# A change to a kernel

A Trainium2 kernel in raw Bass. Each change is traced through the code before it is run; then its result is given, and at the end why.

## The inputs

From the reference program:

~~~python
kernel_name = 'mk_adj_ffn_d1_adj_r2_6ab273'
~~~

The reference program's inputs, by name, type and shape:

~~~text
x: float32 [1354, 256]
adj: float32 [1354, 1354]
L0_gnn_Wq: float32 [256, 256]
L0_gnn_bq: float32 [256]
L0_gnn_Wk: float32 [256, 256]
L0_gnn_bk: float32 [256]
L0_gnn_Wv: float32 [256, 256]
L0_gnn_bv: float32 [256]
L0_ffn_router_w: float32 [256, 8]
L0_ffn_w1: float32 [8, 256, 1024]
L0_ffn_b1: float32 [8, 1024]
L0_ffn_w2: float32 [8, 1024, 256]
L0_ffn_b2: float32 [8, 256]
L0_ffn_gamma: float32 [8, 256]
L0_ffn_beta: float32 [8, 256]
~~~

## The kernel

This version passes the check below. Parts that the changes do not touch are left out, as marked.

~~~python
from contextlib import ExitStack
import numpy as np
import concourse.bass as bass
from concourse import mybir
F32 = mybir.dt.float32
I32 = mybir.dt.int32
F32R = mybir.dt.float32r
U32 = mybir.dt.uint32
BF16 = mybir.dt.bfloat16
ALU = mybir.AluOpType
ACT = mybir.ActivationFunctionType
AX = mybir.AxisListType
P = 128
BANK = 512
LN_EPS = 1e-5
EXPERT_EPS = 1e-6
LEAST = -3.0e38
def block_kernel(nc, x, adj, wqT, wkT, wvT, bias_cols, bv, router_w, w1, b1, w2, norm_rows, out):
    N, D = x.shape
    E, _, F = w1.shape
    K = 2
    T = (N + P - 1) // P
    TAIL = N - (T - 1) * P
    NP = T * P
    DC = D // P
    FC = F // P
    HB = F // BANK
    SLOT_TILES = (K * N + E * (P - 1)) // P
    TK = T * K
    PARTS = 3
    TELL = SLOT_TILES + SLOT_TILES % 2
    ROUTE_STEPS = [(t, min(t + 3, T)) for t in range(0, T, 3)]
    KEY_BANKS = [(b, min(BANK, N - b)) for b in range(0, N, BANK)]
    CHUNKS_PER_BANK = BANK // P
    QK_SCALE = float(D) ** -0.5 / 2
    xf_dram = nc.dram_tensor("xf_rows", (N, D), F32, kind="Internal").ap()
    sum_dram = nc.dram_tensor("sum_rows", (N + P, D), F32, kind="Internal").ap()
    with ExitStack() as ctx:
        arena_at = -(-nc.sbuf_base // 32) * 32
        ctx.enter_context(nc.sbuf_tensor("arena", [P, (nc.sbuf_usable_end - arena_at) // 64 * 64 // 4], F32))
        end = [arena_at]
        start_of = {}
        def place(name, shape, dt=F32, over=None):
            size = -(-int(np.prod(shape[1:])) * (2 if dt == BF16 else 4) // 32) * 32
            if over is None:
                at = end[0]
                end[0] += size
                assert end[0] <= nc.sbuf_usable_end, (name, end[0] - nc.sbuf_usable_end)
            else:
                base, skip = over if isinstance(over, tuple) else (over, 0)
                at = start_of[base] + skip
            start_of[name] = at
            start_of[name + " end"] = at + size
            return nc.alloc_sbuf_tensor_at(name, list(shape), dt, offset=at)
        def chain(base, things):
            made, last = [], base
            for name, shape, dt in things:
                made.append(place(name, shape, dt, over=last))
                last = name + " end"
            return made
        def sem(name):
            return ctx.enter_context(nc.semaphore(name))
        psum = ctx.enter_context(nc.psum_tensor("psum", [P, 8, BANK], F32))
        w2_sb = place("w2_sb", [P, E, FC, D])
        norm_sb = place("norm_sb", [P, E, 3, D])
        x_res = place("x_res", [P, T, D])
        qT = place("qT", [P, DC, NP])
        k_hi = place("k_hi", [P, DC, NP], F32R)
        k_lo = place("k_lo", [P, DC, NP], F32R)
        v_hi = place("v_hi", [P, T, D], F32R)
        v_lo = place("v_lo", [P, T, D], F32R)
        adj_sb = place("adj_sb", [P, 2, N])
# ... lines 73 to 82 left out
        router = place("router", [P, DC, E])
        xn, xnT = chain("prob", [("xn", [P, D], F32), ("xnT", [P, 2, DC, P], F32)])
        assert start_of["xnT end"] <= start_of["prob end"]
        b1_rows, before, ones, member = chain("wqkv", [
            ("b1_rows", [E, F], F32),
            ("before", [P, P], BF16),
            ("ones", [P, P], BF16), ("member", [P, T, E], BF16)])
        assert start_of["member end"] <= start_of["wqkv end"]
        b1_tiles = place("b1_tiles", [P, SLOT_TILES, FC], over="bv_rows")
        assert start_of["b1_tiles end"] <= start_of["bv_rows end"]
        stats = place("stats", [P, 6])
        moments = place("moments", [P, 2])
# ... lines 95 to 105 left out
        row_sum = place("row_sum", [P, 1])
        row_inv = place("row_inv", [P, 1])
        top = place("top", [P, 8])
        top_at = place("top_at", [P, 8], U32)
        best = place("best", [P, T, K])
        best_at = place("best_at", [P, T, K])
        held_dve = place("held_dve", [P, 1])
        held_pool = place("held_pool", [P, 1])
        ident = place("ident", [P, P])
        col = place("col", [P, P])
        part = place("part", [P, 1])
        tile_no = place("tile_no", [P, TELL])
        token_no = place("token_no", [P, T])
        spare = place("spare", [P, 1])
        tile_edges = place("tile_edges", [P, T])
        expert_no = place("expert_no", [P, E])
        order = place("order", [P, E, E])
        lower = place("lower", [P, E, E])
        tile_expert_i = place("tile_expert_i", [P, SLOT_TILES], I32)
        expert_hot = place("expert_hot", [E, SLOT_TILES])
        slot_row = place("slot_row", [P, SLOT_TILES], I32)
        slot_token = place("slot_token", [P, SLOT_TILES], I32)
        slot_gate = place("slot_gate", [P, SLOT_TILES])
        row_now = [place(f"row_now_{u}", [P, 1], I32) for u in range(2)]
        token_now = [place(f"token_now_{u}", [P, 1], I32) for u in range(2)]
        (row_hot, blk_hot, hot, slot_base, slot_pick, slot_f, slot_i, slot_low_i,
         slot_blk_i, slot_low, slot_blk, tile_cmp, tiles_of, start_cmp, block_start, expert_cmp, tile_expert,
         blk_is, slot_tmp, gate_tmp, gates, gate_hi, gate_lo) = chain("qT", [
            ("row_hot", [P, TK, P], F32R),
            ("blk_hot", [P, TK, PARTS, TELL], F32R),
            ("hot", [P, T, K, E], F32), ("slot_base", [P, T, E], F32),
            ("slot_pick", [P, TK, E], F32), ("slot_f", [P, TK], F32), ("slot_i", [P, TK], I32),
            ("slot_low_i", [P, TK], I32), ("slot_blk_i", [P, TK], I32), ("slot_low", [P, TK], F32),
            ("slot_blk", [P, TK], F32), ("tile_cmp", [P, E, T], F32), ("tiles_of", [P, E], F32),
            ("start_cmp", [P, E, E], F32), ("block_start", [P, E], F32),
            ("expert_cmp", [P, SLOT_TILES, E - 1], F32), ("tile_expert", [P, SLOT_TILES], F32),
            ("blk_is", [P, TK, TELL], F32), ("slot_tmp", [P, SLOT_TILES], F32),
            ("gate_tmp", [P, 3, T], F32), ("gates", [P, T, K], F32), ("gate_hi", [P, TK], F32R),
            ("gate_lo", [P, TK], F32)])
        assert start_of["gate_lo end"] <= start_of["v_hi"]
        XB_RING = 4
        x_slot, xT_slot, xb_slot, y_sum, y_mid, y_out = chain("x_res", [
            ("x_slot", [P, 2, D], F32), ("xT_slot", [P, DC, P], F32), ("xb_slot", [P, XB_RING, D], F32),
            ("y_sum", [P, D], F32), ("y_mid", [P, D], F32), ("y_out", [P, 2, D], F32)])
        assert start_of["y_out end"] <= start_of["qT"]
        hT_sb, h_hi_even, h_hi_odd, h_lo_even, h_lo_odd = chain("qT", [
            ("hT_sb", [P, F], F32), ("h_hi_even", [P, FC, P], F32R), ("h_hi_odd", [P, FC, P], F32R),
            ("h_lo_even", [P, FC, P], F32R), ("h_lo_odd", [P, FC, P], F32R)])
        assert start_of["h_lo_odd end"] <= start_of["v_hi"]
        w1_now, w2_hi_even, w2_hi_odd, w2_lo_even, w2_lo_odd = chain("v_hi", [
            ("w1_now", [P, 2, DC, F], F32), ("w2_hi_even", [P, FC, D], F32R), ("w2_hi_odd", [P, FC, D], F32R),
            ("w2_lo_even", [P, FC, D], F32R), ("w2_lo_odd", [P, FC, D], F32R)])
        assert start_of["w2_lo_odd end"] <= start_of["pT_lo end"]
        h_hi, h_lo = (h_hi_even, h_hi_odd), (h_lo_even, h_lo_odd)
        w2_hi, w2_lo = (w2_hi_even, w2_hi_odd), (w2_lo_even, w2_lo_odd)
# ... lines 161 to 204 left out
        xf_ready = sem("xf_ready")
        xfT_done = sem("xfT_done")
        xfT_ready = sem("xfT_ready")
        logits_done = sem("logits_done")
        logit_ready = sem("logit_ready")
        best_ready = sem("best_ready")
        gap_ready = sem("gap_ready")
        gap_exp = sem("gap_exp")
        member_ready = sem("member_ready")
        rank_done = sem("rank_done")
        hot_ready = sem("hot_ready")
        expert_hot_ready = sem("expert_hot_ready")
        experts_ready = sem("experts_ready")
        b1_done = sem("b1_done")
        b1_ready = sem("b1_ready")
        slots_done = sem("slots_done")
        slots_ready = sem("slots_ready")
        token_ready = sem("token_ready")
        xb_ready = sem("xb_ready")
        xT_done = sem("xT_done")
        xT_ready = sem("xT_ready")
        h_done = sem("h_done")
        w2_hi_ready = sem("w2_hi_ready")
        w2_ready = sem("w2_ready")
        h_hi_ready = sem("h_hi_ready")
# ... lines 230 to 243 left out
        relu_step = sem("relu_step")
        pool_step = sem("pool_step")
        block = ctx.enter_context(nc.Block())
        PT_PARTS = []
# ... lines 248 to 252 left out
        PT_BANKS = len(PT_PARTS)
        def turned(bank, at, a, b, rows):
            return psum[0:rows, 3 + bank, at:at + (b - a) * P]
        def chunks(tensor, a, b, rows):
            return tensor[0:rows, a:b, :].rearrange("p j n -> p (j n)")
        def row(a):
            return a.rearrange("p a d -> p (a d)")
        @block.sync
        def _(sp):
# ... lines 262 to 266 left out
            sp.dma_start(bias_qk[:], bias_cols).then_inc(small_loaded, 16)
            sp.dma_start(bv_rows[:, :], bv.rearrange("(a d) -> a d", a=1).broadcast_to((P, D)))\
                .then_inc(small_loaded, 16)
            sp.dma_start(router[:, :, :], router_w.rearrange("(c p) e -> p c e", p=P)).then_inc(small_loaded, 16)
# ... lines 271 to 279 left out
            sp.dma_start(norm_sb[:].rearrange("p e a d -> p (e a d)"), norm_rows.rearrange("(o e) a d -> o (e a d)", o=1)
                         .broadcast_to((P, E * 3 * D))).then_inc(norm_loaded, 16)
            sp.wait_ge(q_done, T)
            sp.dma_start(b1_rows[:], b1).then_inc(b1_loaded, 16)
            def store_tile(t, rows):
                sp.wait_ge(x1_ready, t + 1)
                sp.dma_start(sum_dram[bass.ds(t * P, rows), :], row(x_res[0:rows, bass.ds(t, 1), :]))\
                    .then_inc(x1_stored, 16)
                sp.wait_ge(xf_ready, t + 1)
                sp.dma_start(xf_dram[bass.ds(t * P, rows), :], xf_now[0:rows, :]).then_inc(xf_stored, 16)
            def load_adj(t, u, rows):
                sp.wait_ge(p_ready, t - 1)
                sp.dma_start(adj_sb[0:rows, u, :], adj[bass.ds(t * P, rows), :]).then_inc(adj_loaded[u], 16)
            assert E == T - 3
            with sp.Fori(0, T - 4, 2) as i:
                for u in range(2):
                    load_adj(i + u + 2, u, P)
                    store_tile(i + u, P)
            load_adj(T - 1, (T - 1) % 2, TAIL)
            sp.dma_start(sum_dram[N:N + P, :], x_res[:, 0, :]).then_inc(x1_stored, 16)
            for t in range(T - 3, T):
                store_tile(t, TAIL if t == T - 1 else P)
            def load_w1(i, u):
                e = sp.value_load(tile_expert_i[0:1, bass.ds(i, 1)], min_val=0, max_val=E - 1)
                sp.dma_start(w1_now[:, u:u + 1], w1[bass.ds(e, 1)].rearrange("a (c p) f -> p a c f", p=P))\
                    .then_inc(w1_loaded[u], 16)
            sp.wait_ge(experts_ready, 1)
            sp.wait_ge(pv_done, T)
            load_w1(0, 0)
            load_w1(1, 1)
            sp.wait_ge(h_done, HB)
            load_w1(2, 0)
            with sp.Fori(2, SLOT_TILES - 2, 2) as i:
                for u in range(2):
                    sp.wait_ge(h_done, HB * (i + u))
                    load_w1(i + u + 1, 1 - u)
            sp.wait_ge(sum_added, 16 * SLOT_TILES)
            sp.dma_start(out, sum_dram[0:N, :]).then_inc(out_stored, 16)
            sp.wait_ge(out_stored, 16)
        @block.tensor
        def _(pe):
            def keep_busy(n):
                for _ in range(n):
                    pe.matmul(psum[:, 7, :], ident[:], ident[:].unsqueeze(1).broadcast_to((P, BANK // P, P)),
                              start=True, stop=True)
            pe.wait_ge(consts, 1)
            keep_busy(2)
            def turn_xn(t):
                pe.wait_ge(xn_ready, t + 1)
                for c in range(DC):
                    m = pe.transpose(psum[:, 0, c * P:(c + 1) * P], xn[:, c * P:(c + 1) * P], ident[:])
                m.then_inc(xnT_done, 1)
            def project(t, u):
                pe.wait_ge(xnT_ready, t + 1)
                for w, bank, done in ((1, 1 + u, kv_done), (0, 3 + u, q_done)):
                    if w == 1:
                        for c in range(DC):
                            pe.matmul(psum[:, bank, D:2 * D], xnT[:, u, c, :], wqkv[:, 2, c, :],
                                      start=(c == 0), stop=(c == DC - 1))
                    for o in range(DC):
                        for c in range(DC):
                            m = pe.matmul(psum[:, bank, o * P:(o + 1) * P], wqkv[:, w, c, o * P:(o + 1) * P],
                                          xnT[:, u, c, :], start=(c == 0), stop=(c == DC - 1))
                    m.then_inc(done, 1)
# ... lines 344 to 363 left out
            def scores(t):
                pe.wait_ge(q_ready, t + 1)
                for b, (k0, kn) in enumerate(KEY_BANKS):
                    for c in range(DC):
                        for j, (q, k) in enumerate(((q_hi, k_hi), (q_hi, k_lo), (q_lo, k_hi))):
                            m = pe.matmul(psum[:, b, 0:kn], q[:, c, :], k[:, c, k0:k0 + kn],
                                          start=(c == 0 and j == 0), stop=(c == DC - 1 and j == 2))
                m.then_inc(s_done, 1)
            def turn_probs(t):
                pe.wait_ge(p_ready, t + 1)
                for j in range(T):
                    rows = min(P, N - j * P)
                    a = j % CHUNKS_PER_BANK * P
                    m = pe.transpose(psum[0:rows, 3 + j // CHUNKS_PER_BANK, a:a + P],
                                     prob[:, j * P:j * P + rows], ident[:])
                m.then_inc(pT_done, 1)
            def weigh(p, v, b, first=False, last=False):
                m = None
                for j in range(b * CHUNKS_PER_BANK, min(T, (b + 1) * CHUNKS_PER_BANK)):
                    rows = min(P, N - j * P)
                    m = pe.matmul(psum[:, 6, 0:D], p[0:rows, j, :], v[0:rows, j, :],
                                  start=(first and j == 0), stop=(last and j == T - 1))
                return m
            def weigh_high(t):
                for b in range(PT_BANKS):
                    pe.wait_ge(pT_hi_ready, PT_BANKS * t + b + 1)
                    weigh(pT_hi, v_hi, b, first=True)
                    weigh(pT_hi, v_lo, b)
            def weigh_low(t):
                for b in range(PT_BANKS):
                    pe.wait_ge(pT_lo_ready, PT_BANKS * t + b + 1)
                    m = weigh(pT_lo, v_hi, b, last=True)
                m.then_inc(pv_done, 1)
            def turn_xf(t):
                pe.wait_ge(xf_ready, t + 1)
                for c in range(DC):
                    m = pe.transpose(psum[:, 7, c * P:(c + 1) * P], xf_now[:, c * P:(c + 1) * P], ident[:])
                m.then_inc(xfT_done, 1)
            def logits(t):
                pe.wait_ge(xfT_ready, t + 1)
                for c in range(DC):
                    m = pe.matmul(psum[:, 7, D:D + E], xfT[:, c, :], router[:, c, :],
                                  start=(c == 0), stop=(c == DC - 1))
                m.then_inc(logits_done, 1)
# ... lines 408 to 457 left out
            m.then_inc(slots_done, 1)
            pe.wait_ge(expert_hot_ready, 1)
            pe.wait_ge(b1_loaded, 16)
            for c in range(FC):
# ... lines 462 to 464 left out
            def turn_x(i, u):
                pe.wait_ge(x_gathered[u], 8 * (i - u) + 16)
                for c in range(DC):
                    m = pe.transpose(psum[:, 5, c * P:(c + 1) * P], x_slot[:, u, c * P:(c + 1) * P], ident[:])
                m.then_inc(xT_done, 1)
            def layer1(i, u):
                pe.wait_ge(xT_ready, i + 1)
                pe.wait_ge(w1_loaded[u], 8 * (i - u) + 16)
                for b in range(HB):
                    for f in range(CHUNKS_PER_BANK):
                        at = (b * CHUNKS_PER_BANK + f) * P
                        for c in range(DC):
                            m = pe.matmul(psum[:, 2 * u + b, f * P:(f + 1) * P], w1_now[:, u, c, at:at + P],
                                          xT_slot[:, c, :], start=(c == 0), stop=(c == DC - 1))
                    m.then_inc(h_done, 1)
            def layer2(i, u):
                pe.wait_ge(w2_ready, i + 1)
                pe.wait_ge(h_ready, HB * i + HB)
                for c in range(FC):
                    for j, (h, w) in enumerate(((h_hi, w2_hi), (h_hi, w2_lo), (h_lo, w2_hi))):
                        m = pe.matmul(psum[:, 4 + 2 * u, 0:D], h[u][:, c, :], w[u][:, c, :],
                                      start=(c == 0 and j == 0), stop=(c == FC - 1 and j == 2))
                m.then_inc(z_done, 1)
# ... lines 488 to 506 left out
        def _(dve):
            def hold():
                dve.memset(held_dve[:], 0.0)
            dve.memset(x_res[64:P, T - 1, :], 0.0).then_inc(pad_zeroed, 1)
            dve.memset(minus_half[:], -0.5).then_inc(dve_setup, 1)
            dve.wait_ge(iotas, 1)
            dve.tensor_scalar(ident[:], col[:], part[:, 0:1], None, ALU.is_equal).then_inc(consts, 1)
            def find_moments(t):
                dve.bn_stats(stats[:], row(x_res[:, bass.ds(t, 1), :])).then_inc(moment_step, 1)
                dve.wait_ge(moment_step, 2 * t + 1)
                hold()
                dve.bn_aggr(moments[:], stats[:]).then_inc(moment_step, 1)
                dve.wait_ge(moment_step, 2 * t + 2)
                dve.tensor_scalar(mean[:, bass.ds(t, 1)], moments[:, 0:1], 1.0, None, ALU.mult)
                dve.tensor_scalar(var_eps[:, bass.ds(t, 1)], moments[:, 1:2], LN_EPS, None, ALU.add)\
                    .then_inc(moments_ready, 1)
            def normalise(t):
                dve.wait_ge(rstd_ready, t + 1)
                dve.tensor_scalar(xn[:], row(x_res[:, bass.ds(t, 1), :]), mean[:, bass.ds(t, 1)],
                                  rstd[:, bass.ds(t, 1)], ALU.subtract, ALU.mult).then_inc(xn_ready, 1)
            def take_kv(t):
                kv = psum[:, bass.ds(1 + t % 2, 1), :]
                dve.wait_ge(kv_hi_ready, t + 1)
                for o in range(DC):
                    at = bass.ds(t * P, P)
                    dve.scalar_tensor_tensor(k_lo[:, o, at], row(kv[:, :, o * P:(o + 1) * P]), bias_qk[:, 1, o:o + 1],
                                             k_hi[:, o, at].bitcast(F32), ALU.add, ALU.subtract)
                m = dve.scalar_tensor_tensor(v_lo[:, bass.ds(t, 1), :], kv[:, :, D:2 * D], 1.0,
                                         v_hi[:, bass.ds(t, 1), :].bitcast(F32), ALU.mult, ALU.subtract)
                m.then_inc(kv_ready, 1)
            def take_q(t):
                dve.wait_ge(q_hi_ready, t + 1)
                dve.scalar_tensor_tensor(q_lo[:], qT[:, :, bass.ds(t * P, P)], 1.0, q_hi[:].bitcast(F32),
                                         ALU.mult, ALU.subtract).then_inc(q_ready, 1)
            dve.wait_ge(x0_loaded, 16)
            find_moments(0)
# ... lines 543 to 548 left out
            dve.wait_ge(small_loaded, 48)
            dve.tensor_scalar(q_bias[:], bias_qk[:, 0], QK_SCALE, None, ALU.mult).then_inc(q_bias_ready, 1)
            dve.wait_ge(xnT_done, 2)
            normalise(2)
# ... lines 553 to 568 left out
            dve.memset(ones[:], 1.0)
            dve.tensor_scalar(before[:], col[:], part[:, 0:1], None, ALU.is_gt)
            def take_scores(t, u):
                dve.wait_ge(adj_loaded[u], 8 * (t - u) + 16)
                dve.wait_ge(s_done, t + 1)
                hold()
                dve.tensor_tensor_reduce(adj_sb[:, u, :], psum[:, 0:len(KEY_BANKS), :]
                                         .rearrange("p b n -> p (b n)")[:, 0:N], adj_sb[:, u, :], 2.0, LEAST,
                                         ALU.add, ALU.max, row_max[:]).then_inc(softmax_step, 1)
                dve.wait_ge(softmax_step, t + 1)
                dve.tensor_scalar(neg_max[:], row_max[:], -1.0, None, ALU.mult).then_inc(max_ready, 1)
            def take_probs(t):
                for b, parts in enumerate(PT_PARTS):
                    dve.wait_ge(pT_hi_ready, PT_BANKS * t + b + 1)
                    for bank, at, c0, c1, rows in parts:
                        m = dve.tensor_tensor(chunks(pT_lo, c0, c1, rows), turned(bank, at, c0, c1, rows),
                                              chunks(pT_hi, c0, c1, rows).bitcast(F32), ALU.subtract)
                    m.then_inc(pT_lo_ready, 1)
                dve.reciprocal(row_inv[:], row_sum[:]).then_inc(inv_ready, 1)
            def take_logit(t):
                dve.wait_ge(logits_done, t + 1)
                hold()
                dve.max(top[:], psum[:, 7, D:D + E]).then_inc(top_step, 1)
                dve.wait_ge(top_step, t + 1)
                hold()
                dve.max_index(top_at[:], top[:], psum[:, 7, D:D + E]).then_inc(logit_ready, 1)
                dve.wait_ge(logit_ready, t + 1)
                dve.tensor_scalar(best[:, bass.ds(t, 1), :], top[:, 0:K].unsqueeze(1), 1.0, None, ALU.mult)
                dve.tensor_scalar(best_at[:, bass.ds(t, 1), :], top_at[:, 0:K].unsqueeze(1), 1.0, None, ALU.mult)\
                    .then_inc(best_ready, 1)
            def add_attention(t):
                xt = row(x_res[:, bass.ds(t, 1), :])
                dve.wait_ge(pv_done, t + 1)
                dve.wait_ge(inv_ready, t + 1)
                dve.scalar_tensor_tensor(xt, psum[:, 6, 0:D], row_inv[:, 0:1], xt, ALU.mult, ALU.add)\
                    .then_inc(x1_ready, 1)
                dve.wait_ge(x1_ready, t + 1)
# ... lines 606 to 610 left out
                dve.wait_ge(finish_step, 2 * t + 2)
                dve.tensor_scalar(var2[:], moments2[:, 1:2], LN_EPS, None, ALU.add).then_inc(moments2_ready, 1)
            def norm_x(t, first=False):
                if not first:
                    dve.wait_ge(xfT_done, t)
                    dve.wait_ge(xf_stored, 16 * t)
                dve.wait_ge(rstd2_ready, t + 1)
                dve.tensor_scalar(xf_now[:], row(x_res[:, bass.ds(t, 1), :]), moments2[:, 0:1], rstd2[:, 0:1],
                                  ALU.subtract, ALU.mult).then_inc(xf_ready, 1)
            def attend(t, u, first=False):
                add_attention(t - 1)
                take_probs(t)
                norm_x(t - 1, first)
                take_scores(t + 1, 1 - u)
# ... lines 625 to 629 left out
            take_q(2)
            attend(1, 1, first=True)
            take_q(3)
            take_logit(0)
# ... lines 634 to 649 left out
            take_logit(T - 1)
            steps = [0]
            def link(ins):
                steps[0] += 1
                ins.then_inc(route_step, 1)
                dve.wait_ge(route_step, steps[0])
            dve.wait_ge(best_ready, T)
            dve.wait_ge(routing_consts, 1)
            link(dve.tensor_tensor(hot[:].rearrange("p t k e -> p (t k) e"),
                                   expert_no[:].unsqueeze(1).broadcast_to((P, TK, E)),
                                   best_at[:].rearrange("p t k -> p (t k)").unsqueeze(2).broadcast_to((P, TK, E)),
                                   ALU.is_equal))
            dve.tensor_tensor(member[:], hot[:, :, 0, :], hot[:, :, 1, :], ALU.add).then_inc(member_ready, 1)
            dve.tensor_tensor(gate_tmp[:, 0], best[:, :, 1], best[:, :, 0], ALU.subtract).then_inc(gap_ready, 1)
            dve.wait_ge(gap_exp, 1)
            link(dve.tensor_scalar(gate_tmp[:, 2], gate_tmp[:, 1], 1.0, None, ALU.add))
            link(dve.reciprocal(gates[:, :, 0], gate_tmp[:, 2]))
            link(dve.tensor_tensor(gates[:, :, 1], gate_tmp[:, 1], gates[:, :, 0], ALU.mult))
            gate_flat = gates[:].rearrange("p t k -> p (t k)")
            link(dve.tensor_copy(gate_hi[:], gate_flat))
            dve.tensor_tensor(gate_lo[:], gate_flat, gate_hi[:].bitcast(F32), ALU.subtract)
            dve.wait_ge(rank_done, 1)
            counts = psum[:, 0, T * E:T * E + E].unsqueeze(2).broadcast_to((P, E, T))
            link(dve.tensor_tensor(tile_cmp[:], counts, tile_edges[:].unsqueeze(1).broadcast_to((P, E, T)), ALU.is_gt))
            link(dve.tensor_reduce(tiles_of[:], tile_cmp[:], AX.X, ALU.add))
            link(dve.tensor_tensor(start_cmp[:], lower[:], tiles_of[:].unsqueeze(1).broadcast_to((P, E, E)), ALU.mult))
            link(dve.tensor_reduce(block_start[:], start_cmp[:], AX.X, ALU.add))
            link(dve.tensor_tensor(expert_cmp[:], tile_no[:, 0:SLOT_TILES].unsqueeze(2)
                                   .broadcast_to((P, SLOT_TILES, E - 1)),
                                   block_start[:, 1:E].unsqueeze(1).broadcast_to((P, SLOT_TILES, E - 1)),
                                   ALU.is_ge))
            link(dve.tensor_reduce(tile_expert[:], expert_cmp[:], AX.X, ALU.add))
            dve.tensor_scalar(expert_hot[:], tile_expert[0:E, :], part[0:E, 0:1], None, ALU.is_equal)\
                .then_inc(expert_hot_ready, 1)
            dve.tensor_copy(tile_expert_i[:], tile_expert[:]).then_inc(experts_ready, 1)
            link(dve.scalar_tensor_tensor(slot_base[:], block_start[:].unsqueeze(1).broadcast_to((P, T, E)), float(P),
                                          psum[:, 0, 0:T * E].rearrange("p (t e) -> p t e", e=E),
                                          ALU.mult, ALU.add))
            for k in range(K):
                m = dve.tensor_tensor(slot_pick[:].rearrange("p (t k) e -> p t k e", k=K)[:, :, k, :],
                                      hot[:, :, k, :], slot_base[:], ALU.mult)
            link(m)
            link(dve.tensor_reduce(slot_f[:], slot_pick[:], AX.X, ALU.add))
            link(dve.tensor_copy(slot_i[:], slot_f[:]))
            dve.tensor_scalar(slot_low_i[:], slot_i[:], P - 1, None, ALU.bitwise_and)
            link(dve.tensor_scalar(slot_blk_i[:], slot_i[:], P.bit_length() - 1, None, ALU.logical_shift_right))
            dve.tensor_copy(slot_low[:], slot_low_i[:])
            link(dve.tensor_copy(slot_blk[:], slot_blk_i[:]))
            for t0, t1 in ROUTE_STEPS:
                a0, a1 = t0 * K, t1 * K
                shape = (P, a1 - a0, TELL)
                link(dve.tensor_tensor(blk_is[:, a0:a1], tile_no[:].unsqueeze(1).broadcast_to(shape),
                                       slot_blk[:, a0:a1].unsqueeze(2).broadcast_to(shape), ALU.is_equal))
                for k in range(K):
                    dve.tensor_tensor(blk_hot[:].rearrange("p (t k) c s -> p t k c s", k=K)[:, t0:t1, k, 0],
                                      blk_is[:].rearrange("p (t k) s -> p t k s", k=K)[:, t0:t1, k],
                                      token_no[:, t0:t1].unsqueeze(2).broadcast_to((P, t1 - t0, TELL)), ALU.mult)
                dve.tensor_tensor(blk_hot[:, a0:a1, 1], blk_is[:, a0:a1],
                                  gate_hi[:, a0:a1].bitcast(F32).unsqueeze(2).broadcast_to(shape), ALU.mult)
                dve.tensor_tensor(blk_hot[:, a0:a1, 2], blk_is[:, a0:a1],
                                  gate_lo[:, a0:a1].unsqueeze(2).broadcast_to(shape), ALU.mult)
                dve.tensor_tensor(row_hot[:, a0:a1], col[:].unsqueeze(1).broadcast_to((P, a1 - a0, P)),
                                  slot_low[:, a0:a1].unsqueeze(2).broadcast_to((P, a1 - a0, P)), ALU.is_equal)\
                    .then_inc(hot_ready, 1)
            dve.wait_ge(slots_done, 1)
            found = psum[:, 1, 0:SLOT_TILES]
            dve.tensor_scalar(slot_token[:], found, -1.0, 0.0, ALU.add, ALU.max).then_inc(slots_ready, 1)
            link(dve.tensor_scalar(slot_tmp[:], found, 0.0, spare[:, 0:1], ALU.is_equal, ALU.mult))
            dve.scalar_tensor_tensor(slot_row[:], found, -1.0, slot_tmp[:], ALU.add, ALU.max)
            dve.tensor_reduce(slot_gate[:], psum[:, 1, TELL:3 * TELL].rearrange("p (c s) -> p s c", c=2)
                              [:, 0:SLOT_TILES, :], AX.X, ALU.add).then_inc(slots_ready, 1)
            def expert_of(i):
                return dve.value_load(tile_expert_i[0:1, bass.ds(i, 1)], min_val=0, max_val=E - 1)
            def find_y_moments(i, u, e):
                dve.wait_ge(xb_ready, i + 1)
                dve.wait_ge(z_done, i + 1)
                dve.tensor_tensor(y_sum[:], psum[:, 4 + 2 * u, 0:D], row(xb_slot[:, bass.ds(i % XB_RING, 1), :]), ALU.add)\
                    .then_inc(z_read, 1)
                dve.wait_ge(z_read, i + 1)
# ... lines 729 to 732 left out
                dve.wait_ge(y_step, 4 * i + 2)
                dve.tensor_scalar(var2[:], moments2[:, 1:2], EXPERT_EPS, None, ALU.add).then_inc(y_moments, 1)
                dve.scalar_tensor_tensor(y_mid[:], y_sum[:], moments2[:, 0:1],
                                         row(norm_sb[:, bass.ds(e, 1), 1, :]),
                                         ALU.subtract, ALU.mult).then_inc(y_step, 1)
            def finish_y(i, u, e):
                dve.wait_ge(y_step, 4 * i + 3)
                dve.wait_ge(y_rstd, i + 1)
                dve.scalar_tensor_tensor(y_mid[:], y_mid[:], rstd2[:, 0:1],
                                         row(norm_sb[:, bass.ds(e, 1), 2, :]),
                                         ALU.mult, ALU.add).then_inc(y_step, 1)
                dve.wait_ge(y_step, 4 * i + 4)
                dve.tensor_scalar(y_out[:, u], y_mid[:], slot_gate[:, bass.ds(i, 1)], None, ALU.mult)\
                    .then_inc(y_ready, 1)
            dve.wait_ge(b1_done, 1)
            dve.tensor_copy(b1_tiles[:].rearrange("p i c -> p c i"),
                            psum[:, 2, 0:FC * SLOT_TILES].rearrange("p (c i) -> p c i", c=FC)).then_inc(b1_ready, 1)
            def split_w2(i, u, e, b):
                if b == 0:
                    dve.wait_ge(w2_hi_ready, i + 1)
                cs = slice(b * CHUNKS_PER_BANK, (b + 1) * CHUNKS_PER_BANK)
                m = dve.tensor_tensor(w2_lo[u][:, cs, :].rearrange("p c d -> p (c d)"),
                                      w2_sb[:, bass.ds(e, 1), cs, :].rearrange("p e c d -> p (e c d)"),
                                      w2_hi[u][:, cs, :].rearrange("p c d -> p (c d)").bitcast(F32), ALU.subtract)
                if b == HB - 1:
                    m.then_inc(w2_ready, 1)
            def split_h(i, u, b):
                dve.wait_ge(h_hi_ready, HB * i + b + 1)
                at = slice(b * BANK, (b + 1) * BANK)
                dve.tensor_tensor(h_lo[u][:].rearrange("p c n -> p (c n)")[:, at], hT_sb[:, at],
                                  h_hi[u][:].rearrange("p c n -> p (c n)")[:, at].bitcast(F32), ALU.subtract)\
                    .then_inc(h_ready, 1)
            def step(i, u, finish=True, first=False, last=False):
                e = expert_of(i)
                if finish:
                    e_before = expert_of(i - 2)
                    find_y_moments(i - 2, u, e_before)
                split_w2(i, u, e, 0)
                if finish and not last:
                    if not first:
                        dve.wait_ge(sum_added, 16 * i - 48)
                    finish_y(i - 2, u, e_before)
                split_h(i, u, 0)
                split_w2(i, u, e, 1)
                split_h(i, u, 1)
                if last:
                    dve.wait_ge(sum_added, 16 * i - 48)
                    finish_y(i - 2, u, e_before)
            dve.wait_ge(norm_loaded, 16)
            step(0, 0, finish=False)
            step(1, 1, finish=False)
            step(2, 0, first=True)
            step(3, 1, first=True)
            with dve.Fori(4, SLOT_TILES - 2, 2) as i:
                step(i, 0)
                step(i + 1, 1)
            last = SLOT_TILES - 1
            step(last, 0, last=True)
            for i in (last - 1, last):
                e = expert_of(i)
                find_y_moments(i, i % 2, e)
                dve.wait_ge(sum_added, 16 * (i - 1))
                finish_y(i, i % 2, e)
        @block.scalar
        def _(act):
            def take_xnT(t, u):
                act.wait_ge(xnT_done, t + 1)
                act.activation(xnT[:, u].rearrange("p c n -> p (c n)"), psum[:, 0, 0:D], ACT.Copy)\
                    .then_inc(xnT_ready, 1)
            def take_kv(t, u):
                act.wait_ge(kv_done, t + 1)
                act.activation(v_hi[:, bass.ds(t, 1), :], psum[:, 1 + u:2 + u, D:2 * D], ACT.Copy)
                for o in range(DC):
                    m = act.activation(k_hi[:, o, bass.ds(t * P, P)], psum[:, 1 + u, o * P:(o + 1) * P],
                                       ACT.Identity, bias=bias_qk[:, 1, o:o + 1])
                m.then_inc(kv_hi_ready, 1)
            def take_queries(t, u):
                act.wait_ge(q_done, t + 1)
                for o in range(DC):
                    m = act.activation(qT[:, o, bass.ds(t * P, P)], psum[:, 3 + u, o * P:(o + 1) * P],
                                       ACT.Identity, bias=q_bias[:, o:o + 1], scale=QK_SCALE)
                m.then_inc(qT_ready, 1)
# ... lines 815 to 829 left out
            act.wait_ge(qT_ready, 1)
            act.activation(q_hi[:], qT[:, :, 0:P], ACT.Copy).then_inc(q_hi_ready, 1)
            take_queries(T - 2, 1)
            take_kv(T - 1, 0)
            take_queries(T - 1, 0)
            def take_q(t):
                act.activation(q_hi[:], qT[:, :, bass.ds(t * P, P)], ACT.Copy).then_inc(q_hi_ready, 1)
            def exponentials(t, u):
                act.wait_ge(max_ready, t + 1)
                act.activation(prob[:], adj_sb[:, u, :], ACT.Exp, bias=neg_max[:, 0:1], accum_out=row_sum[:, 0:1])\
                    .then_inc(p_ready, 1)
            def take_probs(t):
                act.wait_ge(pT_done, t + 1)
                for parts in PT_PARTS:
                    for bank, at, c0, c1, rows in parts:
                        m = act.activation(chunks(pT_hi, c0, c1, rows), turned(bank, at, c0, c1, rows), ACT.Copy)
                    m.then_inc(pT_hi_ready, 1)
            def take_xfT(t):
                act.wait_ge(xfT_done, t + 1)
                act.activation(xfT[:].rearrange("p c n -> p (c n)"), psum[:, 7, 0:D], ACT.Copy)\
                    .then_inc(xfT_ready, 1)
            def attend(t, u, next_q=True):
                take_probs(t)
                if next_q:
                    act.wait_ge(s_done, t + 2)
                    take_q(t + 2)
                take_xfT(t - 1)
                act.wait_ge(inv_ready, t + 1)
                exponentials(t + 1, 1 - u)
# ... lines 859 to 874 left out
            act.wait_ge(gap_ready, 1)
            act.activation(gate_tmp[:, 1], gate_tmp[:, 0], ACT.Exp).then_inc(gap_exp, 1)
            act.wait_ge(experts_ready, 1)
            act.wait_ge(pv_done, T)
            act.wait_ge(w2_loaded, 16 * E)
            def expert_of(i):
                return act.value_load(tile_expert_i[0:1, bass.ds(i, 1)], min_val=0, max_val=E - 1)
            def split_w2(i, u):
                e = expert_of(i)
                act.activation(w2_hi[u][:], w2_sb[:, bass.ds(e, 1)].rearrange("p e c d -> p (e c) d"), ACT.Copy)\
                    .then_inc(w2_hi_ready, 1)
            def take_xT(i):
                act.wait_ge(xT_done, i + 1)
                act.activation(xT_slot[:].rearrange("p c n -> p (c n)"), psum[:, 5, 0:D], ACT.Copy)\
                    .then_inc(xT_ready, 1)
            def take_h(i, u, b):
                act.wait_ge(h_done, HB * i + b + 1)
                bias = row(b1_tiles[:, bass.ds(i, 1), :])
                for f in range(CHUNKS_PER_BANK):
                    c = b * CHUNKS_PER_BANK + f
                    m = act.activation(hT_sb[:, c * P:(c + 1) * P], psum[:, 2 * u + b, f * P:(f + 1) * P],
                                       ACT.Relu, bias=bias[:, c:c + 1])
                m.then_inc(relu_step, 1)
            def split_h(i, u, b):
                act.wait_ge(relu_step, HB * i + b + 1)
                at = slice(b * BANK, (b + 1) * BANK)
                act.activation(h_hi[u][:].rearrange("p c n -> p (c n)")[:, at], hT_sb[:, at], ACT.Copy)\
                    .then_inc(h_hi_ready, 1)
            def step(i, u, first=False, last=False):
                if not (first and i < 2):
                    act.wait_ge(z_done, i - 1)
                if not (first and i == 0):
                    split_w2(i, u)
                    act.wait_ge(h_ready, HB * i)
                take_h(i, u, 0)
                split_h(i, u, 0)
                if first:
                    take_xT(i + 1)
                take_h(i, u, 1)
                if not (first or last):
                    take_xT(i + 1)
                split_h(i, u, 1)
            assert HB == 2 and SLOT_TILES % 2 == 1
            split_w2(0, 0)
            act.wait_ge(slots_ready, 2)
            take_xT(0)
            act.wait_ge(b1_ready, 1)
            step(0, 0, first=True)
            step(1, 1, first=True)
            with act.Fori(2, SLOT_TILES - 2, 2) as i:
                step(i, 0)
                step(i + 1, 1)
            step(SLOT_TILES - 1, 0, last=True)
        @block.gpsimd
        def _(pool):
            def hold():
                pool.tensor_tensor(held_pool[:], minus_half[:, 0:1], minus_half[:, 0:1], ALU.mult)
            def iota(tensor, pattern, base, per_partition):
                return pool.iota(tensor[:], pattern, base=base, channel_multiplier=per_partition,
                                 allow_small_or_imprecise_dtypes=True)
            iota(col, [[1, P]], 0, 0)
            iota(part, [[1, 1]], 0, 1).then_inc(iotas, 1)
            pool.wait_ge(dve_setup, 1)
            with pool.Fori(0, T) as t:
                pool.wait_ge(moments_ready, t + 1)
                pool.tensor_tensor(rstd[:, bass.ds(t, 1)], var_eps[:, bass.ds(t, 1)], minus_half[:, bass.ds(t, 1)],
                                   ALU.pow).then_inc(rstd_ready, 1)
            iota(token_no, [[P, T]], 1, 1)
            iota(spare, [[1, 1]], N, 1)
            iota(tile_no, [[1, TELL]], 0, 0)
            iota(tile_edges, [[P, T]], 0, 0)
            iota(expert_no, [[1, E]], 0, 0)
            iota(order, [[1, E], [-1, E]], 0, 0).then_inc(pool_step, 1)
            pool.wait_ge(pool_step, 1)
            pool.tensor_scalar(lower[:], order[:], 0.0, None, ALU.is_gt).then_inc(routing_consts, 1)
            pool.wait_ge(small_loaded, 48)
            with pool.Fori(0, T) as t:
                pool.wait_ge(xn_ready, t + 1)
                pool.tensor_tensor(x_res[:, bass.ds(t, 1), :], x_res[:, bass.ds(t, 1), :],
                                   bv_rows[:].unsqueeze(1), ALU.add).then_inc(bv_added, 1)
            def rsqrt(t, ready, done):
                pool.wait_ge(ready, t + 1)
                pool.tensor_tensor(rstd2[:], var2[:], minus_half[:, 0:1], ALU.pow).then_inc(done, 1)
            with pool.Fori(0, T) as t:
                rsqrt(t, moments2_ready, rstd2_ready)
            def gather(i, u, first=False):
                tokens = slot_token[:, i:i + 1] if first else token_now[u][:, 0:1]
                if not first:
                    pool.tensor_copy(token_now[u][:], slot_token[:, bass.ds(i, 1)]).then_inc(token_ready, 1)
                    pool.wait_ge(token_ready, i - 1)
                    hold()
                pool.indirect_dma_start(x_slot[:, u], None, xf_dram, bass.IndirectOffsetOnAxis(ap=tokens, axis=0))\
                    .then_inc(x_gathered[u], 16)
            def add_bias(i, u):
                e = pool.value_load(tile_expert_i[0:1, bass.ds(i, 1)], min_val=0, max_val=E - 1)
                pool.wait_ge(xT_done, i + 1)
                pool.tensor_tensor(xb_slot[:, bass.ds(i % XB_RING, 1), :], x_slot[:, u:u + 1],
                                   norm_sb[:, bass.ds(e, 1), 0, :], ALU.add).then_inc(xb_ready, 1)
                pool.wait_ge(xb_ready, i + 1)
            def add_rows(i, u, first=False):
                pool.tensor_copy(row_now[u][:], slot_row[:, bass.ds(i, 1)]).then_inc(index_ready, 1)
                if not first:
                    pool.wait_ge(sum_added, 16 * i)
                pool.wait_ge(index_ready, i + 1)
                pool.wait_ge(y_ready, i + 1)
                hold()
                pool.indirect_dma_start(sum_dram, bass.IndirectOffsetOnAxis(ap=row_now[u][:, 0:1], axis=0),
                                        y_out[:, u], None, compute_op=ALU.add).then_inc(sum_added, 16)
            def step(i, u, prefetch=True, first=False):
                rsqrt(i - 2, y_moments, y_rstd)
                add_bias(i + 1, 1 - u)
                if prefetch:
                    gather(i + 3, 1 - u)
                add_rows(i - 2, u, first)
            pool.wait_ge(xf_stored, 16 * T)
            pool.wait_ge(x1_stored, 16 * (T + 1))
            pool.wait_ge(norm_loaded, 16)
            pool.wait_ge(slots_ready, 1)
            gather(0, 0, first=True)
            gather(1, 1, first=True)
            for i in range(3):
                add_bias(i, i % 2)
                gather(i + 2, i % 2)
            pool.wait_ge(slots_ready, 2)
            step(2, 0, first=True)
            step(3, 1)
            with pool.Fori(4, SLOT_TILES - 4, 2) as i:
                step(i, 0)
                step(i + 1, 1)
            last = SLOT_TILES - 1
            for i in range(last - 2, last):
                step(i, i % 2, prefetch=False)
            for i in range(last - 2, SLOT_TILES):
                rsqrt(i, y_moments, y_rstd)
                add_rows(i, i % 2)
_INS = ["x", "adj", "wqT", "wkT", "wvT", "bias_cols", "bv", "router_w", "w1", "b1", "w2", "norm_rows"]
def kernel(x, adj, L0_gnn_Wq, L0_gnn_bq, L0_gnn_Wk, L0_gnn_bk, L0_gnn_Wv, L0_gnn_bv, L0_ffn_router_w, L0_ffn_w1,
# ... lines 1012 to 1020 left out
    for name in _INS:
        a = np.ascontiguousarray(given[name])
        arrays[name] = a
        args.append(nc.dram_tensor(name, a.shape, mybir.dt.from_np(a.dtype), kind="ExternalInput").ap())
    out = nc.dram_tensor("out", arrays["x"].shape, F32, kind="ExternalOutput").ap()
# ... lines 1026 to 1029 left out
~~~

## The check

Each version is built for the chip and then run in the instruction-level simulator with its race detector on. The run must end, and the outputs must be finite and agree with the reference within bounds. A version can fail by a data race, a semaphore race, a deadlock, NaN or inf, wrong values, a read of memory that it has not written, or a refusal by the build. The simulator fills memory that was never written with NaN and refuses most reads of bytes that still belong to an earlier tile. The race detector takes semaphore waits and drains, with what follows from them, as order. Queue order serves between TensorE's matmuls and transposes, except in the row-tile case below; on another engine it does not order a compute instruction's write after an earlier compute instruction's read, whatever the distance. It also counts as data races, when nothing orders them, two engines on one PSUM bank and 32-partition quadrant, reads included; two matmuls from different row tiles of one tiling mode into one bank and quadrant; and two Pool instructions in which different Q7 cores both read or both write the same 16 partitions, the cores being counted from each operand's start partition. A wait on an engine's compute instruction covers its earlier compute instructions. Most reads of SBUF or PSUM bytes last written under another tensor's name are refused, padding included.

## Change 1, to the kernel above

~~~diff
--- before.py
+++ after.py
@@ -115,7 +115,7 @@
         col = place("col", [P, P])
         part = place("part", [P, 1])
         tile_no = place("tile_no", [P, TELL])
-        token_no = place("token_no", [P, T])
+        told = place("told", [P, TK, PARTS])
         spare = place("spare", [P, 1])
         tile_edges = place("tile_edges", [P, T])
         expert_no = place("expert_no", [P, E])
@@ -129,8 +129,8 @@
         row_now = [place(f"row_now_{u}", [P, 1], I32) for u in range(2)]
         token_now = [place(f"token_now_{u}", [P, 1], I32) for u in range(2)]
         (row_hot, blk_hot, hot, slot_base, slot_pick, slot_f, slot_i, slot_low_i,
-         slot_blk_i, slot_low, slot_blk, tile_cmp, tiles_of, start_cmp, block_start, expert_cmp, tile_expert,
-         blk_is, slot_tmp, gate_tmp, gates, gate_hi, gate_lo) = chain("qT", [
+         slot_blk_i, slot_low, slot_blk, tile_cmp, tiles_of, start_cmp, block_start, expert_cmp,
+         blk_is, slot_tmp, gate_tmp, gates, gate_hi) = chain("qT", [
             ("row_hot", [P, TK, P], F32R),
             ("blk_hot", [P, TK, PARTS, TELL], F32R),
             ("hot", [P, T, K, E], F32), ("slot_base", [P, T, E], F32),
@@ -138,11 +138,10 @@
             ("slot_low_i", [P, TK], I32), ("slot_blk_i", [P, TK], I32), ("slot_low", [P, TK], F32),
             ("slot_blk", [P, TK], F32), ("tile_cmp", [P, E, T], F32), ("tiles_of", [P, E], F32),
             ("start_cmp", [P, E, E], F32), ("block_start", [P, E], F32),
-            ("expert_cmp", [P, SLOT_TILES, E - 1], F32), ("tile_expert", [P, SLOT_TILES], F32),
+            ("expert_cmp", [P, SLOT_TILES, E], F32),
             ("blk_is", [P, TK, TELL], F32), ("slot_tmp", [P, SLOT_TILES], F32),
-            ("gate_tmp", [P, 3, T], F32), ("gates", [P, T, K], F32), ("gate_hi", [P, TK], F32R),
-            ("gate_lo", [P, TK], F32)])
-        assert start_of["gate_lo end"] <= start_of["v_hi"]
+            ("gate_tmp", [P, 3, T], F32), ("gates", [P, T, K], F32), ("gate_hi", [P, TK], F32R)])
+        assert start_of["gate_hi end"] <= start_of["v_hi"]
         XB_RING = 4
         x_slot, xT_slot, xb_slot, y_sum, y_mid, y_out = chain("x_res", [
             ("x_slot", [P, 2, D], F32), ("xT_slot", [P, DC, P], F32), ("xb_slot", [P, XB_RING, D], F32),
@@ -214,6 +213,7 @@
         rank_done = sem("rank_done")
         hot_ready = sem("hot_ready")
         expert_hot_ready = sem("expert_hot_ready")
+        starts_ready = sem("starts_ready")
         experts_ready = sem("experts_ready")
         b1_done = sem("b1_done")
         b1_ready = sem("b1_ready")
@@ -290,7 +290,7 @@
             def load_adj(t, u, rows):
                 sp.wait_ge(p_ready, t - 1)
                 sp.dma_start(adj_sb[0:rows, u, :], adj[bass.ds(t * P, rows), :]).then_inc(adj_loaded[u], 16)
-            assert E == T - 3
+            assert T % 2 == 1
             with sp.Fori(0, T - 4, 2) as i:
                 for u in range(2):
                     load_adj(i + u + 2, u, P)
@@ -666,22 +666,16 @@
             link(dve.reciprocal(gates[:, :, 0], gate_tmp[:, 2]))
             link(dve.tensor_tensor(gates[:, :, 1], gate_tmp[:, 1], gates[:, :, 0], ALU.mult))
             gate_flat = gates[:].rearrange("p t k -> p (t k)")
+            dve.tensor_copy(told[:, :, 1], gate_flat)
             link(dve.tensor_copy(gate_hi[:], gate_flat))
-            dve.tensor_tensor(gate_lo[:], gate_flat, gate_hi[:].bitcast(F32), ALU.subtract)
+            dve.tensor_tensor(told[:, :, 2], gate_flat, gate_hi[:].bitcast(F32), ALU.subtract)
             dve.wait_ge(rank_done, 1)
             counts = psum[:, 0, T * E:T * E + E].unsqueeze(2).broadcast_to((P, E, T))
             link(dve.tensor_tensor(tile_cmp[:], counts, tile_edges[:].unsqueeze(1).broadcast_to((P, E, T)), ALU.is_gt))
             link(dve.tensor_reduce(tiles_of[:], tile_cmp[:], AX.X, ALU.add))
             link(dve.tensor_tensor(start_cmp[:], lower[:], tiles_of[:].unsqueeze(1).broadcast_to((P, E, E)), ALU.mult))
-            link(dve.tensor_reduce(block_start[:], start_cmp[:], AX.X, ALU.add))
-            link(dve.tensor_tensor(expert_cmp[:], tile_no[:, 0:SLOT_TILES].unsqueeze(2)
-                                   .broadcast_to((P, SLOT_TILES, E - 1)),
-                                   block_start[:, 1:E].unsqueeze(1).broadcast_to((P, SLOT_TILES, E - 1)),
-                                   ALU.is_ge))
-            link(dve.tensor_reduce(tile_expert[:], expert_cmp[:], AX.X, ALU.add))
-            dve.tensor_scalar(expert_hot[:], tile_expert[0:E, :], part[0:E, 0:1], None, ALU.is_equal)\
-                .then_inc(expert_hot_ready, 1)
-            dve.tensor_copy(tile_expert_i[:], tile_expert[:]).then_inc(experts_ready, 1)
+            dve.tensor_reduce(block_start[:], start_cmp[:], AX.X, ALU.add).then_inc(starts_ready, 1)
+            dve.wait_ge(starts_ready, 1)
             link(dve.scalar_tensor_tensor(slot_base[:], block_start[:].unsqueeze(1).broadcast_to((P, T, E)), float(P),
                                           psum[:, 0, 0:T * E].rearrange("p (t e) -> p t e", e=E),
                                           ALU.mult, ALU.add))
@@ -700,14 +694,9 @@
                 shape = (P, a1 - a0, TELL)
                 link(dve.tensor_tensor(blk_is[:, a0:a1], tile_no[:].unsqueeze(1).broadcast_to(shape),
                                        slot_blk[:, a0:a1].unsqueeze(2).broadcast_to(shape), ALU.is_equal))
-                for k in range(K):
-                    dve.tensor_tensor(blk_hot[:].rearrange("p (t k) c s -> p t k c s", k=K)[:, t0:t1, k, 0],
-                                      blk_is[:].rearrange("p (t k) s -> p t k s", k=K)[:, t0:t1, k],
-                                      token_no[:, t0:t1].unsqueeze(2).broadcast_to((P, t1 - t0, TELL)), ALU.mult)
-                dve.tensor_tensor(blk_hot[:, a0:a1, 1], blk_is[:, a0:a1],
-                                  gate_hi[:, a0:a1].bitcast(F32).unsqueeze(2).broadcast_to(shape), ALU.mult)
-                dve.tensor_tensor(blk_hot[:, a0:a1, 2], blk_is[:, a0:a1],
-                                  gate_lo[:, a0:a1].unsqueeze(2).broadcast_to(shape), ALU.mult)
+                shape = (P, a1 - a0, PARTS, TELL)
+                dve.tensor_tensor(blk_hot[:, a0:a1], blk_is[:, a0:a1].unsqueeze(2).broadcast_to(shape),
+                                  told[:, a0:a1].unsqueeze(3).broadcast_to(shape), ALU.mult)
                 dve.tensor_tensor(row_hot[:, a0:a1], col[:].unsqueeze(1).broadcast_to((P, a1 - a0, P)),
                                   slot_low[:, a0:a1].unsqueeze(2).broadcast_to((P, a1 - a0, P)), ALU.is_equal)\
                     .then_inc(hot_ready, 1)
@@ -939,7 +928,8 @@
                 pool.wait_ge(moments_ready, t + 1)
                 pool.tensor_tensor(rstd[:, bass.ds(t, 1)], var_eps[:, bass.ds(t, 1)], minus_half[:, bass.ds(t, 1)],
                                    ALU.pow).then_inc(rstd_ready, 1)
-            iota(token_no, [[P, T]], 1, 1)
+            pool.iota(told[:].rearrange("p (t k) c -> p t k c", k=K)[:, :, :, 0], [[P, T], [0, K]], base=1,
+                      channel_multiplier=1, allow_small_or_imprecise_dtypes=True)
             iota(spare, [[1, 1]], N, 1)
             iota(tile_no, [[1, TELL]], 0, 0)
             iota(tile_edges, [[P, T]], 0, 0)
@@ -957,6 +947,23 @@
                 pool.tensor_tensor(rstd2[:], var2[:], minus_half[:, 0:1], ALU.pow).then_inc(done, 1)
             with pool.Fori(0, T) as t:
                 rsqrt(t, moments2_ready, rstd2_ready)
+            steps = [1]
+            def link(ins):
+                steps[0] += 1
+                ins.then_inc(pool_step, 1)
+                pool.wait_ge(pool_step, steps[0])
+            assert E == 8
+            pool.wait_ge(starts_ready, 1)
+            link(pool.tensor_tensor(expert_cmp[:], tile_no[:, 0:SLOT_TILES].unsqueeze(2)
+                                    .broadcast_to((P, SLOT_TILES, E)),
+                                    block_start[:].unsqueeze(1).broadcast_to((P, SLOT_TILES, E)), ALU.is_ge))
+            for n in (4, 2, 1):
+                link(pool.tensor_tensor(expert_cmp[:, :, 0:n], expert_cmp[:, :, 0:n], expert_cmp[:, :, n:2 * n],
+                                        ALU.add))
+            count = expert_cmp[:, :, 0:1].rearrange("p i e -> p (i e)")
+            pool.tensor_scalar(tile_expert_i[:], count, -1.0, None, ALU.add).then_inc(experts_ready, 1)
+            pool.tensor_scalar(expert_hot[:], count[0:E], -1.0, part[0:E, 0:1], ALU.add, ALU.is_equal)\
+                .then_inc(expert_hot_ready, 1)
             def gather(i, u, first=False):
                 tokens = slot_token[:, i:i + 1] if first else token_now[u][:, 0:1]
                 if not first:
~~~

### Trace

1. The diff, in order.
   - `token_no` [P, T] gives way to `told` [P, TK, PARTS].
   - The qT chain drops `tile_expert` and `gate_lo`, widens `expert_cmp` to E columns, and its end assertion names `gate_hi`.
   - Semaphore `starts_ready` is added, and the sync assertion becomes `T % 2 == 1`.
   - DVE writes `told[:, :, 1]` and `told[:, :, 2]`. It no longer computes `expert_cmp`, `tile_expert`, `expert_hot` or `tile_expert_i`, and it increments `starts_ready`.
   - Four kinds of DVE product per route step become one product over [P, a, PARTS, TELL].
   - The Pool iota fills `told[..., 0]`.
   - Pool takes over `expert_cmp`, three halving adds, `tile_expert_i` and `expert_hot`.

2. Sizes. The old assertion `E == T - 3` held and the new `E == 8` gives T = 11 and TK = 22, and 11 is odd. `told` takes 22*3*4 = 264 B, padded to 288, against 64 for `token_no`, a growth of 224 B. The arena total cannot be formed from the printed lines. In the chain the removed `tile_expert` and `gate_lo` offset the extra `expert_cmp` column, so the end stays near its old place.

3. Does the later tenant of qT overwrite `expert_cmp`? With DC = 2 and F = 1024 (sizes consistent with the bank slices and `HB == 2`), the `hT_sb` chain takes 5*4096 = 20480 B. Taking SLOT_TILES = 29 and TELL = 30: `row_hot` 11264 + `blk_hot` 7920 + `hot` 704 + `slot_base` 352 + `slot_pick` 704 = 20944, already past 20480, and `expert_cmp` lies higher. No clash at that size.

4. Are the old tenants of those bytes finished when Pool writes them? Pool executes `pool.wait_ge(starts_ready, 1)`. DVE increments it after `rank_done` and its linked chain, which itself writes this region after `best_ready`. The order that served DVE passes to Pool through the semaphore.

5. Values in `told`. The iota gives 1 + 128*t + p for both k, equal to the old token numbers. Its bytes are finished before `order` completes, Pool waits on `pool_step` 1, then `lower` increments `routing_consts`, which DVE awaits. Column 1 holds the full gate, not `gate_hi`. Multiplied by 0 or 1 and written to the F32R `blk_hot`, it rounds as the copy into `gate_hi` does. Column 2 is gate minus `gate_hi`, read after the `link` on `gate_hi`. Both columns are finished by later links before the first `blk_hot` product.

6. Is the merged product legal? Output free dims are (a, 3, TELL). Input 0 has steps (TELL, 0, 1) and input 1 has (3, 1, 0): three free dims each. The Trainium skill, in its page on DVE scalar operands and state, describes the tensor-tensor form as three 3-D patterns, which fits when the partition is counted apart. `blk_is` was linked just before. `hot_ready` still sits on `row_hot`, after the product, so PE's wait covers it.

7. Pool arithmetic. `expert_cmp[i, e]` is 1 where i >= `block_start[e]`. The adds with n = 4, 2, 1 sum eight columns into column 0. Since `block_start[0]` = 0, the count is at least 1, and count minus 1 equals the former sum over e = 1..7. `expert_hot` compares count minus 1 with `part`, as before. All operands are in SBUF and start at partition 0, so each Q7 core works on its own rows. Waits are `pool_step` 2, 3, 4, 5, matching one increment each after the initial 1. Each add writes over its own first input element by element and reads disjoint columns for the second.

8. Could the new waits deadlock? Pool reaches `starts_ready` after its T rsqrt trips, which DVE feeds before routing. DVE waits for `starts_ready` from its own instruction only. PE's `expert_hot_ready` then comes from Pool, which needs nothing later from PE. No cycle.

9. Who reads `tile_expert_i` now that Pool writes it?
   - SP: `sp.wait_ge(experts_ready, 1)`. ACT: the same wait. Ordered.
   - DVE: `expert_of(0)` comes after `dve.wait_ge(b1_done, 1)`. PE waits for `expert_hot_ready` before the b1 matmuls, and `expert_hot` follows `tile_expert_i` on Pool, so the wait covers the earlier write. The b1 increment lies in omitted lines, but `b1_done` is by name theirs.
   - Pool: `e = pool.value_load(tile_expert_i[0:1, bass.ds(i, 1)], ...)` in `add_bias`, taken up next.

10. Is Pool's own load ordered after Pool's write? After the write come `expert_hot`, then waits `xf_stored` 16*T, `x1_stored` 16*(T+1), `norm_loaded` 16, `slots_ready` 1, then gathers 0 and 1, then `add_bias(0, 0)`, whose first instruction is the load. `xT_done` 1 is awaited only after it.
   - `xf_stored` and `x1_stored` are stores that SP issues before it waits for `experts_ready`.
   - `norm_loaded` is an early load.
   - `slots_ready` reaches 1 from DVE's `slot_token`, after `slots_done`. PE increments `slots_done` before `pe.wait_ge(expert_hot_ready, 1)`, and its `hot_ready` inputs come from the DVE chain, which waits on `starts_ready` and `route_step`, never on Pool's result.
   - The two first gathers carry no wait, and they read `slot_token`.
   None of these implies that the `tile_expert_i` write completed.

11. Did the removed block supply that order? Yes: DVE wrote `tile_expert_i` earlier than the linked chain leading to `slots_ready`, so Pool's wait on `slots_ready` covered it. The move took the writer out of that chain, and Pool has no `wait_ge(experts_ready, 1)`. Does queue order close it? The Trainium skill's PSUM page separates sequencer-only instructions from engine instructions: the sequencer only waits for prior instructions to be dispatched, not to complete. The GPSIMD page adds that completion gates only what waits on the semaphore. A register load therefore has no stated order after the write. The check takes waits and drains as order, and none is printed here. Whether `value_load` or the gather adds a drain inside is not visible.

12. Later trips: `add_bias(1, 1)` follows the `xT_done` 1 wait. PE's `turn_x` stands after its `expert_hot_ready` wait, so from i = 1 the loads are ordered. Only the first load is exposed. In time the short Pool chain would usually finish well before DVE's slot chain, so values would likely be right and the fault would show as a missing order.

13. Weighing: arithmetic, layout, semaphore counts and the other readers close. The unclosed place is Pool's first `value_load` of `tile_expert_i` against Pool's unawaited `tensor_scalar` write. The forecast is a data race on that buffer, with doubt only over a drain hidden in the load or the gathers.

Verdict before the run: it fails with a data race (chance of passing: 36 in 100).

### Result

The version was refused by the build.

~~~text
AssertionError: tensor_tensor on nc.gpsimd: is_ge with in0 dt.float32, in1 dt.float32 and out dt.float32 has no Pool-engine datapath: with a floating-point out the Pool engine runs only pow, or add, subtract and mult on floating-point inputs (neuron-cc: NCC_IBIR766 "the Pool engine only supports pow/add/subtract/mult for float TensorTensor", or NCC_IXCG966 / NCC_IXCG083 when in0 is a 32- or 64-bit integer); use nc.vector.tensor_tensor
  line 1033, in kernel: block_kernel(nc, *args, out)
  line 917, in block_kernel: @block.gpsimd
  line 957, in _: link(pool.tensor_tensor(expert_cmp[:], tile_no[:, 0:SLOT_TILES].unsqueeze(2)
~~~

## Trying a fix

The build refuses `pool.tensor_tensor` with `is_ge`: with a floating-point out the Pool engine has only pow, add, subtract and mult there. The change brought this in by moving the `expert_cmp` comparison from DVE to Pool, and step 7 checked only its arithmetic. The repair can form the same zeros and ones on Pool: subtract `block_start` from `tile_no`, link, then compare with 0.0 by `tensor_scalar`, the form in which `lower` already uses `is_gt`. Tile numbers and starts are small integers, so the difference is exact. The later halving adds use a permitted operation. Returning the comparison to DVE would undo the move. The refusal also hides the gap of steps 10 and 11: Pool's first `value_load` of `tile_expert_i` has no wait for its writer, so `experts_ready` is awaited too.

~~~diff
--- before.py
+++ after.py
@@ -957,5 +957,6 @@
             link(pool.tensor_tensor(expert_cmp[:], tile_no[:, 0:SLOT_TILES].unsqueeze(2)
                                     .broadcast_to((P, SLOT_TILES, E)),
-                                    block_start[:].unsqueeze(1).broadcast_to((P, SLOT_TILES, E)), ALU.is_ge))
+                                    block_start[:].unsqueeze(1).broadcast_to((P, SLOT_TILES, E)), ALU.subtract))
+            link(pool.tensor_scalar(expert_cmp[:], expert_cmp[:], 0.0, None, ALU.is_ge))
             for n in (4, 2, 1):
                 link(pool.tensor_tensor(expert_cmp[:, :, 0:n], expert_cmp[:, :, 0:n], expert_cmp[:, :, n:2 * n],
@@ -997,4 +998,5 @@
             pool.wait_ge(x1_stored, 16 * (T + 1))
             pool.wait_ge(norm_loaded, 16)
+            pool.wait_ge(experts_ready, 1)
             pool.wait_ge(slots_ready, 1)
             gather(0, 0, first=True)
~~~

Subtract is a permitted operation, and the linked `tensor_scalar` restores the zeros and ones in place. `link` counts for itself, so the `pool_step` waits become 2 to 6. No space is added. The new `experts_ready` wait follows Pool's own increment and cannot deadlock. The remaining risk is the build: `is_ge` there, the int32 output of `tile_expert_i`, or the pair add and `is_equal` for `expert_hot` may be refused on Pool as well. Chance of passing: 77 in 100.

The patched version passed the check.

The run confirms that the build accepts the subtract followed by the `tensor_scalar` compare, and that the whole version passes; it was not run on a chip. It cures the fault and keeps the comparison on Pool, at the price of one more linked Pool instruction. "step 7 checked only its arithmetic" is false: that step also checked partitions, waits and overlap. No run tested the `experts_ready` wait alone, so its need is not proven.

## Why change 1 failed

The rule that decides comes from the message: on Pool, the operations of a `tensor_tensor` with a floating-point output are a short list, and a compare is not on it. Before the change the same compare was a `dve.tensor_tensor`, so that list did not apply. The halving adds are on the list, and `lower` and `expert_hot` compare by `tensor_scalar`, a different instruction kind.

On a chip. The build refuses this version, so no program exists and nothing reaches a chip.

The trace in hindsight. Step 7 worked out values, partitions, waits and overlap, but never asked whether Pool has `ALU.is_ge` as a float32 `tensor_tensor`. Moving an instruction from `dve` to `pool` made that the first question. In the printed lines of the kernel before the change, Pool's `tensor_tensor` calls use only `mult`, `pow` and `add`, and its one compare, `lower`, is a `tensor_scalar`. That was a hint and not proof.

Steps 10 and 11 named a possible second fault: Pool's first `value_load` of `tile_expert_i` with no wait on `experts_ready`. The build stopped earlier, and no version in which Pool writes `tile_expert_i` without that wait was run, so the race was neither shown nor ruled out. The patched version has `pool.wait_ge(experts_ready, 1)` before the gathers and `add_bias`. Step 13 is false where it counts the arithmetic as closed and calls that load the unclosed place: the refused compare was open too, and a build refusal precedes any race. The verdict had the failure right and its kind wrong. Step 1 also miscounted: the old route step held three kinds of product into `blk_hot` (token, `gate_hi`, `gate_lo`) in four instructions, which does not affect the outcome.

To carry over. When a change moves an elementwise instruction from DVE to Pool, check the operation together with the instruction kind and dtypes: a float32 `tensor_tensor` on Pool takes pow, add, subtract or mult, and `is_ge` is refused. Do this before tracing order or values.
